# A change to a kernel

A Trainium2 kernel in raw Bass. Each change is traced through the code before it is run; then its result is given, and at the end why.

## The inputs

The reference program's inputs, by name, type and shape:

~~~text
x: float32 [16, 64, 512]
ctx_4096: float32 [16, 64, 512]
fside_Bx32xSxS2_0: float32 [16, 32, 64, 64]
mask_1x1xSxS2_ff0: float32 [1, 1, 64, 64]
mask_BxSxS2_bk0: bool [16, 64, 64]
L0_xattn_q_proj_w: float32 [4096, 512]
L0_xattn_k_proj_w: float32 [1024, 512]
L0_xattn_v_proj_w: float32 [1024, 512]
L0_xattn_o_proj_w: float32 [512, 4096]
L0_xattn_q_norm_w: float32 [128]
L0_xattn_k_norm_w: float32 [128]
L0_ffn_weight: float32 [512, 512]
L0_ffn_bias: float32 [512]
L0_ffn_gate_w: float32 [8, 512]
L0_ffn_in_channel_scale: float32 [8, 512]
L0_ffn_out_channel_scale: float32 [8, 512]
L1_xattn_Wq: float32 [512, 512]
L1_xattn_bq: float32 [512]
L1_xattn_Wk: float32 [512, 512]
L1_xattn_bk: float32 [512]
L1_ffn_W_base: float32 [512, 512]
L1_ffn_b_base: float32 [512]
L1_ffn_enc0: float32 [32, 512]
L1_ffn_enc1: float32 [8, 512]
L1_ffn_coefs0: float32 [3, 512, 32]
L1_ffn_coefs1: float32 [3, 512, 8]
L1_ffn_mask0: bool [3, 512, 32]
L1_ffn_mask1: bool [3, 512, 8]
L2_xattn_Wq: float32 [512, 4096]
L2_xattn_Wk: float32 [512, 4096]
L2_xattn_Wv: float32 [512, 4096]
L2_xattn_Wo: float32 [4096, 512]
L2_ffn_W_base: float32 [512, 512]
L2_ffn_b_base: float32 [512]
L2_ffn_W_gate: float32 [8, 512]
L2_ffn_W_thr: float32 [512]
L2_ffn_b_thr: float32 [1]
L2_ffn_A_w: float32 [8, 16, 512]
L2_ffn_B_w: float32 [8, 512, 16]
L3_xattn_Wq: float32 [512, 4096]
L3_xattn_Wk: float32 [512, 512]
L3_xattn_Wv: float32 [512, 512]
L3_xattn_Wo: float32 [4096, 512]
L3_ffn_W_base: float32 [512, 512]
L3_ffn_b_base: float32 [512]
L3_ffn_W_router: float32 [8, 512]
L3_ffn_A: float32 [8, 16, 512]
L3_ffn_B: float32 [8, 512, 16]
~~~

## The kernel

This version passes the check below. Parts that the changes do not touch are left out, as marked.

~~~python
import math
from contextlib import ExitStack
import concourse.bass as bass
from concourse import mybir
FP32 = mybir.dt.float32
FP16 = mybir.dt.float16
BF16 = mybir.dt.bfloat16
U8 = mybir.dt.uint8
U32 = mybir.dt.uint32
ALU = mybir.AluOpType
ACT = mybir.ActivationFunctionType
AX = mybir.AxisListType
RMAX = bass.bass_isa.ReduceOp.max
P = 128
B, S, D = 16, 64, 512
TOK = B * S
TILES = TOK // P
KC = D // P
HG = 4
# ... lines 20 to 29 left out
R40 = 40
def at(t, per, plus):
    if isinstance(t, int):
        return per * t + plus
    r, d = t
    return r * (2 * per) + (per * d + plus)
class Signal:
    def __init__(self, sem, base=0):
        self.sem, self.base = sem, base
    def by(self, value):
        if isinstance(value, int):
            value = max(value, 0)
        return self.sem, value + self.base
class Chain:
    def __init__(self, signal):
        self.own, self.sem, self.count, self.base, self.per = signal, signal.sem, 0, 0, 0
    def next(self, t=0):
        self.count += 1
        return self.own.by(at(t, self.per, self.base + self.count) if self.per else self.base + self.count)
    def start_periods(self, first, per):
        self.base, self.per, self.count = self.base + self.count - first * per, per, 0
    def next_period(self, check=True):
        assert not check or self.count == self.per, (self.count, self.per)
        self.count = 0
    def end_periods(self, t):
        self.base, self.per = self.base + self.per * t, 0
# ... lines 56 to 59 left out
def parity(t):
    return (t if isinstance(t, int) else t[1]) % 2
class Attention:
    CHAIN = {"dve": {0: 0, 2: 16, 3: 8}, "pool": {0: 23, 2: 17, 3: 12}}
    def __init__(self, k, layer, dram, before, before_count):
        self.k, self.layer, self.dram = k, layer, dram
        self.before, self.before_count = before, before_count
        self.tiles = {0: ["Q0", "Q1", "Q2", "Q3", "K0", "V0"],
                      2: [f"{w}{h}" for w in "QKV" for h in range(4)],
                      3: [f"Q{h}" for h in range(4)]}[layer]
# ... lines 70 to 76 stand in the diff
                 "turned", "turned_hi", "turned_lo", "mixed", "mixed_hi", "mixed_lo", "outp", "xadd",
                 "stat", "rstd", "xn", "xt", "xt_hi", "xt_lo", "dve", "pool"]
        names += {0: ["k_tot", "k_rs", "k_n", "k_nhi", "k_nlo", "q_tot", "q_rs"],
                  2: ["bias0", "bias1", "bias_sum", "masks"],
                  3: ["kv", "kv_hi", "kv_lo", "ctx_in", "ctx_hi", "ctx_lo", "kv_scale"]}[layer]
        self.misc_per = self.NK + (6 if layer == 0 else 0)
# ... lines 83 to 85 left out
        totals |= dict.fromkeys(("misc", "misc_read"), self.NP + 7 * self.misc_per + 1 + (6 if layer == 0 else 0))
        totals |= dict.fromkeys(("proj", "proj_hi", "proj_lo"), 16 * self.NT)
        totals |= dict.fromkeys(("xn", "xt", "xt_hi", "xt_lo"), TILES)
        totals |= dict.fromkeys(("scores", "top", "exped", "rinv", "probs", "turned", "turned_hi", "turned_lo",
# ... lines 90 to 95 stand in the diff
        out, tile, misc = [], 0, 0
        for slot in range(8):
            b = slot - 4
# ... lines 99 to 108 left out
            normed = slot % 4 if self.layer == 0 and t != 8 else None
# ... lines 110 to 122 left out
            if squared is not None:
                out.append(("w_squares", squared))
            if ok(b - 1):
# ... lines 126 to 134 stand in the diff
            if ok(b - 2):
                out.append(("mix", b - 2))
            if normed == 2:
                out.append(("k_rms", slot // 4))
            if made is not None:
                out.append(("w_convert", made))
            if ok(b - 3):
# ... lines 142 to 147 stand in the diff
        if chain:
            chain.start_periods(1, per)
        with eng.Fori(0, 3) as r:
            for d in (1, 2):
                emit((r, d), self.events(None))
                if chain:
                    chain.next_period()
        emit(7, self.events(7))
        if chain:
            chain.next_period(False)
        emit(8, self.events(8))
        if chain:
            chain.end_periods(8)
    def group(self, t, b):
        return (parity(t) + b // 8) % 2
    def slab(self, kind, par, part):
        k = self.k
        if kind == "o":
            return k.wo[:, par, part]
        if kind == "q" or self.layer == 2:
            return k.wproj[:, "qkv".index(kind), par, part]
        if self.layer == 0:
            return k.wsmall[:, "qkv".index(kind) - 1, par, part]
        return k.wproj[:, 0, 1, part] if kind == "k" else k.wo[:, 1, part]
    def raw(self, j, kind):
        if self.layer == 0 and kind in "kv":
            return self.k.raw[:, j % 2, 0:512].rearrange("p (c n) -> p c n", c=KC)
# ... lines 175 to 198 stand in the diff
        def bias(t, b):
            if isinstance(t, int):
                n = 8 * t + b
                src = self.dram["bias"][n]
                free = n - 1
            else:
                n = at(t, 8, b)
                src = self.dram["bias"][bass.ds(n, 1)].rearrange("o p n -> (o p) n")
                free = at(t, 8, b - 1)
            sp.wait_ge(*s["biased"].by(free))
            sp.dma_start(k.bias_in[:, b % 2, :], src).then_inc((s["bias0"], s["bias1"])[b % 2].sem, 16)
        def emit(t, events):
            kinds = {7: 1, 8: 0}.get(t, self.NK) if isinstance(t, int) else self.NK
            for slot in range(8):
                if self.layer == 2 and (not isinstance(t, int) or 0 <= 8 * t + slot - 4 < UNITS):
                    bias(t, slot - 4)
# ... lines 215 to 246 stand in the diff
            for h in range(4):
                act.activation(k.hid_ctx(0, h), k.ctx_in_view(h), ACT.Copy,
                               scale=k.joint[:, 0:1]).then_inc(s["ctx_hi"].sem, 1)
        for t in range(TILES):
            act.wait_ge(*s["xt"].by(t + 1))
            if self.layer == 3:
                act.activation(k.hid_lat(0, t), bank[t % 2][:, :].rearrange("p (c b n) -> p c b n", c=KC, b=2),
                               ACT.Copy).then_inc(s["xt_hi"].sem, 1)
# ... lines 255 to 262 left out
        def emit(t, events):
            for e in events:
                if e[0] == "w_squares":
                    n, kind = e[1], self.kinds[e[1]]
                    jl = self.NP + n + self.NK * parity(t)
                    if kind == "o":
                        par, free = parity(t), (s["outp"], at(t, 8, -7))
                        if self.layer == 3 and par:
                            act.wait_ge(*s["kv"].by(32))
                    else:
                        par, free = 1 - parity(t), (s["proj"], at(t, 2 * self.NT, 0))
                        if self.layer == 3:
# ... lines 275 to 285 stand in the diff
                    count = at(t, 2 * self.NT, m + 1)
                    src = bank[m % 2][:, :]
# ... lines 288 to 307 left out
                elif e[0] == "k_turn":
                    _, misc, part = e
# ... lines 310 to 315 left out
                    act.activation(k.qrow[:, :], bank[7][:, :], ACT.Copy).then_inc(s["misc_read"].sem, 1)
# ... lines 317 to 354 left out
    def mix_dst(self, b, part):
        a = self.k.A[:, b % 2, part, :]
# ... lines 357 to 372 stand in the diff
            for c in range(KC):
                ins = pe.transpose(bank[t % 2][:, c * P:(c + 1) * P], k.Sm[:, t % 2, c * P:(c + 1) * P], k.ident[:, :])
            ins.then_inc(s["xt"].sem, 1)
        pe.wait_ge(*s["xt_lo"].by(TILES))
        if self.layer == 3:
            pe.wait_ge(*s["w_lo"].by(2))
            pe.wait_ge(*s["ctx_lo"].by(4))
            for m in range(32):
# ... lines 381 to 391 left out
                ins.then_inc(s["kv"].sem, 1)
            pe.wait_ge(*s["kv_lo"].by(32))
        def emit(t, events):
            par = parity(t)
# ... lines 396 to 403 stand in the diff
                    if m == 0:
                        pe.wait_ge(*s["w_lo"].by(at(t, self.NK, self.NP - (self.layer != 3))))
                    if name == "V0":
                        pe.wait_ge(*s["w_lo"].by(at(t, self.NK, self.NP)))
# ... lines 408 to 417 left out
                    for c in range(KC):
# ... lines 419 to 421 left out
                        else:
# ... lines 423 to 426 left out
                            else:
                                src = k.xt if kind == "q" else k.ct
# ... lines 429 to 437 left out
                    ins.then_inc(s["misc"].sem, 1)
# ... lines 439 to 446 left out
                    ins.then_inc(s["misc"].sem, 1)
# ... lines 448 to 453 left out
                    ins.then_inc(s["misc"].sem, 1)
# ... lines 455 to 521 left out
    def keys3(self, t, b, i, b2):
# ... lines 523 to 525 left out
        return self.k.kt3[:, i, bass.ds(kvh, 1), bat, :].rearrange("p o n -> p (o n)")
    def values3(self, t, b, i, b2):
        kvh, bat = self.kvh(t, b), 2 * (b % 8) + b2
# ... lines 529 to 553 stand in the diff
               .then_inc(s["masks"].sem, 1)
        if self.layer == 3:
            dve.wait_ge(*s["kv_scale"].by(1))
            for h in range(4):
                dve.wait_ge(*s["ctx_hi"].by(h + 1))
                dve.scalar_tensor_tensor(out=k.hid_ctx(1, h), in0=k.ctx_in_view(h),
                                         scalar=k.joint[:, 0:1], in1=k.hid_ctx(0, h),
                                         op0=ALU.mult, op1=ALU.subtract).then_inc(s["ctx_lo"].sem, 1)
# ... lines 562 to 583 left out
        if self.layer == 3:
            for m in range(32):
                dve.wait_ge(*s["kv_hi"].by(m + 1))
                dve.tensor_tensor(k.kv3(m, 1), bank[m % 2][:, :], k.kv3(m, 0), ALU.subtract).then_inc(s["kv_lo"].sem, 1)
        def emit(t, events):
            par = parity(t)
# ... lines 590 to 599 stand in the diff
                    name = self.tiles[m - self.NT * part]
# ... lines 601 to 631 left out
                    dve.tensor_copy(k.peak[:, 5:6], k.peak[:, 4:5]).then_inc(s["misc_read"].sem, 1)
# ... lines 633 to 640 left out
                    dve.tensor_copy(k.qtot2[:, :], k.qtot[:, :]).then_inc(s["misc_read"].sem, 1)
# ... lines 642 to 699 left out
                elif e[0] == "mix":
                    b = e[1]
                    dve.wait_ge(*s["mixed_hi"].by(at(t, 8, b + 1)))
                    dve.tensor_tensor(self.mix_dst(b, 1), self.mix_src(), self.mix_dst(b, 0),
                                      ALU.subtract).then_inc(s["mixed_lo"].sem, 1)
                elif e[0] == "out":
# ... lines 706 to 708 left out
# ... lines 709 to 773 stand in the diff
            par = parity(t)
            for e in events:
                if e[0] == "w_sum":
                    _, n, misc = e
                    kind = self.kinds[n]
                    pp = par if kind == "o" else 1 - par
                    pool.wait_ge(*(s["xadd"] if kind == "o" else s["top"]).by(at(t, 8, -7 if kind == "o" else -3 if self.layer == 0 else 0)))
# ... lines 781 to 787 stand in the diff
                    pool.wait_ge(*s["k_n"].by(at(t, 2, part)))
                    tt(k.krs[:, :], k.ktot[:, :], k.c_mhalf.broadcast_to([P, 4]), ALU.pow, t, s["k_rs"])
                elif e[0] == "q_turn":
                    _, misc, part = e
                    pool.wait_ge(*s["misc_read"].by(at(t, self.misc_per, self.NP + misc + 1)))
# ... lines 793 to 795 left out
                elif e[0] == "scores" and self.layer == 2:
# ... lines 797 to 800 left out
                    mask = k.mask2[:, pair:pair + 1, :].broadcast_to([P, HG, S])
                    tt(bias, bias, mask, ALU.add, t, s["bias_sum"])
                elif e[0] == "rinv":
                    b = e[1]
                    pool.wait_ge(*s["rinv"].by(at(t, 8, b + 1)))
# ... lines 806 to 816 stand in the diff
        eng.wait_ge(*self.before.by(self.before_count))
    def pool_front(self, pool):
        k, s = self.k, self.s
        pool.wait_ge(*s["stat"].by(1))
        pool.tensor_tensor(k.rstd[:, :], k.var[:, :], k.c_mhalf.broadcast_to([P, 8]), ALU.pow).then_inc(s["rstd"].sem, 1)
# ... lines 822 to 861 left out
        self.osc = v(14208, [2, D])
# ... lines 863 to 865 left out
        for dst, src in ((self.w[:, :, :], d["w"]), (self.gate[:, :, :], d["gate"]), (self.ics, d["ics"]),
                         (self.ocs, d["ocs"]), (self.bias[:, :], d["bias"].partition_broadcast(P))):
            sp.dma_start(dst, src).then_inc(s["w"].sem, 16)
    def pool(self, pool):
        self.begin(pool)
        self.pool_front(pool)
        pool.wait_ge(*self.s["w"].by(80))
        self.pool_bias(pool, self.bias[:, :])
    def act(self, act):
        k, s, bank = self.k, self.s, self.k.bank
# ... lines 876 to 892 left out
        k, s, bank = self.k, self.s, self.k.bank
        self.begin(dve)
        ch = Chain(s["dve"])
# ... lines 896 to 917 left out
        k, s, bank = self.k, self.s, self.k.bank
# ... lines 919 to 967 left out
        for dst, src in ((self.ctx_t[:, :, :], d["ctx_t"]), (self.wk[:, :, :], d["wk"]), (self.b[:, 0:4], d["bk"]),
                         (self.wq[:, :, :], d["wq"]), (self.b[:, 4:8], d["bq"]), (self.ctx, d["ctx"])):
            sp.dma_start(dst, src).then_inc(s["w"].sem, 16)
    def pool(self, pool):
        k, s = self.k, self.s
        self.begin(pool)
        self.pool_front(pool)
        for j in range(2):
            pool.wait_ge(*s["rinv"].by(j + 1))
            E = k.E[:, j, :].rearrange("p (h n) -> p h n", h=HG)
            pool.tensor_tensor(E, E, bc(k.rinv[:, j, :], P), ALU.mult).then_inc(s["probs"].sem, 1)
    def act(self, act):
        k, s, bank = self.k, self.s, self.k.bank
# ... lines 981 to 1003 left out
        k, s, bank = self.k, self.s, self.k.bank
        self.begin(dve)
        ch = Chain(s["dve"])
# ... lines 1007 to 1023 left out
        k, s, bank = self.k, self.s, self.k.bank
# ... lines 1025 to 1058 left out
class FourierFFN(Front):
    def __init__(self, k, before, count, dram):
# ... lines 1061 to 1072 stand in the diff
        for dst, src in ((self.co[:, :, :, :], d["co"]), (self.mask, d["mask"]), (self.f[:, :, :], d["f"]),
# ... lines 1074 to 1083 stand in the diff
        act.wait_ge(*s["g"].by(1))
        act.activation(self.g[0:R40, :], bank[2][0:R40, :], ACT.Copy, scale=0.5).then_inc(s["g_s"].sem, 1)
        self.act_front(act)
        act.wait_ge(*s["one"].by(1))
# ... lines 1088 to 1093 stand in the diff
        ch = Chain(s["dve"])
        dve.wait_ge(*s["w"].by(96))
        dve.tensor_tensor(self.co[:, :, :, :], self.co[:, :, :, :], self.mask, ALU.mult).then_inc(ch.sem, 1)
        dve.wait_ge(*ch.next())
        dve.tensor_tensor(self.ws[:, :, :], self.co[:, :, 0, :], self.co[:, :, 1, :], ALU.add).then_inc(ch.sem, 1)
        dve.wait_ge(*ch.next())
        dve.tensor_tensor(self.ws[:, :, :], self.ws[:, :, :], self.co[:, :, 2, :], ALU.add).then_inc(s["ws"].sem, 1)
        self.dve_front(dve, ch)
# ... lines 1102 to 1107 stand in the diff
        pe.wait_ge(*s["w"].by(96))
        pe.wait_ge(*s["ws"].by(1))
# ... lines 1110 to 1113 left out
        for h in range(2):
# ... lines 1115 to 1118 left out
            ins.then_inc(s["et"].sem, 1)
        pe.wait_ge(*s["g_s"].by(1))
        for t in range(TILES):
            pe.wait_ge(*s["x"].by(t - 1))
            pe.wait_ge(*s["et_s"].by(t // 4 + 1))
            out = bank[5 + t % 2][:, :]
# ... lines 1125 to 1130 stand in the diff
                         before, count, dram)
        self.layer, self.G = layer, 9 if layer == 2 else 8
        v = k.view
        self.w = v(8192, [KC, D])
        self.gate = v(10240, [KC, self.G])
# ... lines 1136 to 1144 stand in the diff
        self.bthr, self.iota = v(next(cols), [1]), v(next(cols), [8])
    def sp(self, sp):
        self.begin(sp)
# ... lines 1148 to 1150 left out
        if self.layer == 2:
# ... lines 1152 to 1157 stand in the diff
                sp.wait_ge(*s["x"].by(t + 1))
                sp.dma_start(d["out"][t * P:(t + 1) * P, :], self.k.x[:, t, :]).then_inc(s["out"].sem, 16)
            sp.wait_ge(*s["out"].by(16 * TILES))
    def all_loads(self):
        return 96 if self.layer == 2 else 80
    def pool(self, pool):
        k, s = self.k, self.s
        self.begin(pool)
        if self.layer == 3:
            for e in range(E8):
                ins = pool.memset(self.iota[:, e:e + 1], float(e))
            ins.then_inc(s["iota"].sem, 1)
# ... lines 1170 to 1175 stand in the diff
        self.act_front(act)
# ... lines 1177 to 1179 left out
            act.activation(self.e9[:, 0:8], self.z9[:, 0:8], ACT.Exp).then_inc(s["ex"].sem, 1)
# ... lines 1181 to 1189 stand in the diff
        col = lg[:, :, 8:9].rearrange("p t o -> p (t o)")
        z9, thr = self.z9[:, 0:8], self.thr[:, :]
        dve.wait_ge(*s["lg"].by(1))
        dve.tensor_scalar(z9, col, self.bthr[:, 0:1], -1.0, ALU.add, ALU.mult).then_inc(ch.sem, 1)
# ... lines 1194 to 1196 left out
        dve.tensor_scalar(self.p1[:, :], self.e9[:, 0:8], 1.0, None, ALU.add).then_inc(ch.sem, 1)
# ... lines 1198 to 1264 left out
    def dve(self, dve):
        k, s, bank = self.k, self.s, self.k.bank
        self.begin(dve)
        ch = Chain(s["dve"])
# ... lines 1269 to 1271 left out
        for q in range(2):
            dve.wait_ge(*s["h"].by(q + 1))
            g = self.g2[:, q * 32:q * 32 + 32]
            dve.tensor_tensor(self.hw[:, q * 4:q * 4 + 4, :].rearrange("p t (e r) -> p (t e) r", e=E8),
                              bank[3 + q][:, :].rearrange("p (m r) -> p m r", r=R16), bc(g, R16), ALU.mult)\
               .then_inc(s["hw"].sem, 1)
        for t in range(TILES):
# ... lines 1279 to 1284 stand in the diff
        self.pe_front(pe)
# ... lines 1286 to 1298 left out
                ins.then_inc(s["h"].sem, 1)
# ... lines 1300 to 1306 stand in the diff
            for c in range(KC):
                pe.matmul(out, k.xtf[:, c, t * P:(t + 1) * P], self.w[:, c, :], start=c == 0, stop=False)
# ... lines 1309 to 1314 stand in the diff
        names = ["x", "ctx", "ctx_t", "norms", "mask", "fill", "rows", "peak", "factor", "c_hi", "c_lo",
# ... lines 1316 to 1318 left out
    def sp(self, sp):
        k, s, d = self.k, self.s, self.dram
        sp.dma_start(self.ctx[:, :, :], d["ctx"]).then_inc(s["ctx"].sem, 16)
# ... lines 1322 to 1328 left out
            sp.dma_start(k.mask0[rows, rows], d["mask"]).then_inc(s["mask"].sem, 16)
# ... lines 1330 to 1332 left out
        ch = Chain(s["act"])
# ... lines 1334 to 1352 left out
        ch = Chain(s["dve"])
# ... lines 1354 to 1366 left out
    def pool(self, pool):
        k, s = self.k, self.s
        ch = Chain(s["pool"])
        pool.memset(k.ones[:, :], 1.0)
        pool.memset(k.select[:, :, :], 0.0).then_inc(ch.sem, 1)
        pool.wait_ge(*ch.next())
        for h in range(HG):
            pool.memset(k.select[:, h, h:h + 1], 1.0)
        for i, v in enumerate((-0.5, 0.5, C_W, 1.0 / C_W, EPS, SCALE, C_X, 1.0 / C_X, C_N, SCALE / C_N, 1e-30)):
            pool.memset(k.consts[:, i:i + 1], v)
        pool.memset(k.ident[:, :], 0.0).then_inc(ch.sem, 1)
        pool.wait_ge(*ch.next())
        pool.affine_select(out=k.ident[:, :], in_=k.ident[:, :], compare_op=ALU.not_equal, fill=1.0,
                           base=0, pattern=[[-1, P]], channel_multiplier=1).then_inc(ch.sem, 1)
        pool.wait_ge(*ch.next())
        def tt(o, a, b, op):
            pool.tensor_tensor(o, a, b, op).then_inc(ch.sem, 1)
            pool.wait_ge(*ch.next())
        tiny = k.consts[:, 10:11]
        pool.wait_ge(*s["rows"].by(1))
        pool.partition_all_reduce(k.peak[:, 1:2], k.peak[:, 0:1], P, RMAX).then_inc(ch.sem, 1)
        pool.wait_ge(*ch.next())
        tt(k.peak[:, 1:2], k.peak[:, 1:2], tiny, ALU.add)
        tt(k.s_c[:, 0:1], k.peak[:, 1:2], k.c_mhalf, ALU.pow)
        tt(k.inv_c[:, 0:1], k.peak[:, 1:2], k.c_half, ALU.pow)
        tt(k.inv_c[:, 0:1], k.inv_c[:, 0:1], k.consts[:, 7:8], ALU.mult)
        pool.tensor_tensor(k.s_c[:, 0:1], k.s_c[:, 0:1], k.consts[:, 6:7], ALU.mult).then_inc(s["factor"].sem, 1)
        pool.wait_ge(*s["wq"].by(1))
        pool.partition_all_reduce(k.peak[:, 3:4], k.peak[:, 2:3], P, RMAX).then_inc(ch.sem, 1)
        pool.wait_ge(*ch.next())
        tt(k.peak[:, 3:4], k.peak[:, 3:4], tiny, ALU.add)
        tt(k.small[:, 10:11], k.peak[:, 3:4], k.c_mhalf, ALU.pow)
        tt(k.small[:, 10:11], k.small[:, 10:11], k.consts[:, 8:9], ALU.mult)
        tt(k.wqk[:, 0:1], k.wqk[:, 0:1], k.small[:, 10:11], ALU.mult)
        tt(k.kscale[:, 0:1], k.peak[:, 3:4], k.c_half, ALU.pow)
        pool.tensor_tensor(k.kscale[:, 0:1], k.kscale[:, 0:1], k.consts[:, 9:10], ALU.mult).then_inc(s["wfac"].sem, 1)
# ... lines 1403 to 1405 left out
        def sb(name, shape, dt=FP32):
# ... lines 1407 to 1433 left out
        self.raw = sb("raw", [P, 2, 2048])
# ... lines 1435 to 1437 left out
        self.mask_u8, self.mask2 = sb("mask_u8", [P, TILES, S], U8), sb("mask2", [P, TILES, S])
        self.mask0, self.blocks = sb("mask0", [P, P]), sb("blocks", [P, P])
        self.ident, self.ones = sb("ident", [P, P]), sb("ones", [P, P])
        self.consts, self.small = sb("consts", [P, 16]), sb("small", [P, 16])
        c = lambda i: self.consts[:, i:i + 1]
        self.c_mhalf, self.c_half, self.c_cw, self.c_icw, self.c_eps, self.c_scale = (c(i) for i in range(6))
        for_all = lambda name, n: sb(name, [P, n])
        self.w_ss, self.w_tot, self.w_scale = for_all("w_ss", 2), for_all("w_tot", 2), for_all("w_scale", 2)
        self.inv = [for_all(f"inv_{w}", 2) for w in "qkvo"]
        self.qk, self.osc, self.eps_q, self.eps_k = (for_all(n, 2) for n in ("qk", "osc", "eps_q", "eps_k"))
        self.s_c, self.inv_c, self.joint = for_all("s_c", 1), for_all("inv_c", 1), for_all("joint", 2)
        self.wqk, self.kscale, self.peak = for_all("wqk", 1), for_all("kscale", 1), for_all("peak", 8)
        self.tmp_t, self.rows = for_all("tmp", 1), for_all("rows", 8)
        self.tmp = self.tmp_t[:, 0:1]
# ... lines 1452 to 1455 left out
        self.bank = [ctx.enter_context(nc.psum_tensor(f"bank{i}", [P, 512], FP32)) for i in range(8)]
# ... lines 1457 to 1512 left out
def build(nc, d, out):
    with ExitStack() as ctx:
# ... lines 1515 to 1519 left out
        f1 = FourierFFN(k, x1.s["x"], TILES, d["f1"])
        a2 = Attention(k, 2, d["a2"], f1.s["x"], TILES)
# ... lines 1522 to 1527 stand in the diff
        @block.sync
        def _(sp):
# ... lines 1530 to 1567 left out
        return nc.dram_tensor(name, a.shape, mybir.dt.from_np(a.dtype), kind="ExternalInput").ap()
# ... lines 1569 to 1603 left out
    co = np.concatenate([i["L1_ffn_coefs0"], i["L1_ffn_coefs1"]], axis=2)
# ... lines 1605 to 1623 left out
~~~

## The check

Each version is built for the chip and then run in the instruction-level simulator with its race detector on. The run must end, and the outputs must be finite and agree with the reference within bounds. A version can fail by a data race, a semaphore race, a deadlock, NaN or inf, wrong values, a read of memory that it has not written, or a refusal by the build. The simulator fills memory that was never written with NaN and refuses most reads of bytes that still belong to an earlier tile. The race detector takes semaphore waits and drains, with what follows from them, as order. Queue order serves between TensorE's matmuls and transposes, except in the row-tile case below; on another engine it does not order a compute instruction's write after an earlier compute instruction's read, whatever the distance. It also counts as data races, when nothing orders them, two engines on one PSUM bank and 32-partition quadrant, reads included; two matmuls from different row tiles of one tiling mode into one bank and quadrant; and two Pool instructions in which different Q7 cores both read or both write the same 16 partitions, the cores being counted from each operand's start partition. A wait on an engine's compute instruction covers its earlier compute instructions. Most reads of SBUF or PSUM bytes last written under another tensor's name are refused, padding included.

## Change 1, to the kernel above

~~~diff
--- before.py
+++ after.py
@@ -70,7 +70,7 @@
         self.NT = len(self.tiles)
         self.per_slot = {6: [2, 2, 1, 1], 12: [3] * 4, 4: [1] * 4}[self.NT]
         self.pre = ["q", "k", "v"] if layer != 3 else ["k", "v", "q"]
-        self.kinds = ["o", "q", "k", "v"] if layer != 3 else ["o", "q"]
+        self.kinds = {0: ["o", "k", "q", "v"], 2: ["o", "q", "k", "v"], 3: ["o", "q"]}[layer]
         self.NP, self.NK = len(self.pre), len(self.kinds)
         names = ["raw0", "raw1", "w_ss", "w_tot", "w_scale", "w_hi", "w_lo", "misc", "misc_read",
                  "proj", "proj_hi", "proj_lo", "scores", "biased", "top", "exped", "rinv", "probs",
@@ -90,6 +90,8 @@
                                  "mixed", "mixed_hi", "mixed_lo", "outp", "xadd"), UNITS)
         totals |= {"biased": 0 if layer == 3 else UNITS}
         self.s = k.signals(f"a{layer}", names, totals)
+        self.own = Chain(self.s["pool"])
+        self.ahead = layer != 0
     def events(self, t):
         ok = lambda b: t is None or 0 <= 8 * t + b < UNITS
         kinds = {7: 1, 8: 0}.get(t, self.NK)
@@ -126,9 +128,6 @@
                 out.append(("turn", b - 1))
             if todo:
                 out.append(("tile", todo.pop(0), slot // 4))
-            if normed == 2:
-                out.append(("q_sum", misc, slot // 4))
-                misc += 1
             if normed == 3:
                 out.append(("k_turn", misc, slot // 4))
                 misc += 1
@@ -142,6 +141,9 @@
                 out.append(("out", b - 3))
             if todo:
                 out.append(("tile", todo.pop(0), slot // 4))
+            if normed == 2:
+                out.append(("q_sum", misc, slot // 4))
+                misc += 1
         return out
     def periods(self, eng, emit, chain=None, per=0):
         emit(0, self.events(0))
@@ -175,24 +177,27 @@
         return self.k.raw[:, j % 2, :].rearrange("p (c n) -> p c n", c=KC)
     def xt(self, part, c, lo, n):
         return self.k.xt[:, part, c, lo:lo + n]
+    def load(self, sp, kind, g, j, free):
+        k, s = self.k, self.s
+        sp.wait_ge(*s["w_lo"].by(free))
+        src = self.dram[kind]
+        if kind in "kv" and self.layer == 3:
+            src = src[0]
+        elif isinstance(g, int):
+            src = src[g]
+        else:
+            src = src[bass.ds(g, 1)].rearrange("o p n -> (o p) n")
+        dst = k.raw[:, j % 2, 0:src.shape[-1]]
+        sp.dma_start(dst, src).then_inc((s["raw0"], s["raw1"])[j % 2].sem, 16)
+    def sp_ahead(self, sp):
+        if self.layer == 2:
+            sp.dma_start(self.k.mask_u8[:, :, :], self.dram["mask"]).then_inc(self.s["masks"].sem, 16)
+        for j, kind in enumerate(self.pre):
+            self.load(sp, kind, 0, j, j - 1)
     def sp(self, sp):
         k, s = self.k, self.s
-        raws = (s["raw0"], s["raw1"])
-        def load(kind, g, j, free):
-            sp.wait_ge(*s["w_lo"].by(free))
-            src = self.dram[kind]
-            if kind in "kv" and self.layer == 3:
-                src = src[0]
-            elif isinstance(g, int):
-                src = src[g]
-            else:
-                src = src[bass.ds(g, 1)].rearrange("o p n -> (o p) n")
-            dst = k.raw[:, j % 2, 0:src.shape[-1]]
-            sp.dma_start(dst, src).then_inc(raws[j % 2].sem, 16)
-        if self.layer == 2:
-            sp.dma_start(k.mask_u8[:, :, :], self.dram["mask"]).then_inc(s["masks"].sem, 16)
-        for j, kind in enumerate(self.pre):
-            load(kind, 0, j, j - 1)
+        if not self.ahead:
+            self.sp_ahead(sp)
         if self.layer == 3:
             sp.wait_ge(*self.before.by(self.before_count))
             sp.dma_start(k.ctx_in[:, :, :], self.dram["ctx_t"]).then_inc(s["ctx_in"].sem, 16)
@@ -215,32 +220,37 @@
                 if slot % 2 == 0 and slot // 2 < kinds:
                     n, kind = slot // 2, self.kinds[slot // 2]
                     g = at(t, 1, 0 if kind == "o" else 1)
-                    load(kind, g, self.NP + self.NK * 0 + n + (self.NK * parity(t)),
+                    self.load(sp, kind, g, self.NP + self.NK * 0 + n + (self.NK * parity(t)),
                          at(t, self.NK, self.NP + n - 1))
         self.periods(sp, emit)
+    def squares(self, act, kind, j, par, raw_count, free=None):
+        s = self.s
+        if free:
+            act.wait_ge(*free[0].by(free[1]))
+        act.wait_ge(*(s["raw0"], s["raw1"])[j % 2].by(raw_count))
+        junk = self.slab(kind, par, 0).bitcast(BF16)
+        act.activation(junk, self.raw(j, kind), ACT.Square,
+                       accum_out=self.k.w_ss[:, j % 2:j % 2 + 1]).then_inc(s["w_ss"].sem, 1)
+    def high(self, act, kind, j, par, count):
+        act.wait_ge(*self.s["w_scale"].by(count))
+        act.activation(self.slab(kind, par, 0), self.raw(j, kind), ACT.Copy,
+                       scale=self.k.w_scale[:, j % 2:j % 2 + 1]).then_inc(self.s["w_hi"].sem, 1)
+    def squares_ahead(self, act, j):
+        self.squares(act, self.pre[j], j, 0, 16 * (j // 2 + 1))
+    def high_ahead(self, act, j):
+        self.high(act, self.pre[j], j, 0, j + 1)
+    def act_ahead(self, act):
+        self.squares_ahead(act, 0)
+        for j in range(self.NP):
+            if j + 1 < self.NP:
+                self.squares_ahead(act, j + 1)
+            self.high_ahead(act, j)
     def act(self, act):
         k, s = self.k, self.s
-        raws = (s["raw0"], s["raw1"])
         bank = k.bank
         act.wait_ge(*self.before.by(self.before_count))
-        def squares(kind, j, par, raw_count, free=None):
-            if free:
-                act.wait_ge(*free[0].by(free[1]))
-            act.wait_ge(*raws[j % 2].by(raw_count))
-            junk = self.slab(kind, par, 0).bitcast(BF16)
-            act.activation(junk, self.raw(j, kind), ACT.Square,
-                           accum_out=k.w_ss[:, j % 2:j % 2 + 1]).then_inc(s["w_ss"].sem, 1)
-        def convert(kind, j, par, count):
-            act.wait_ge(*s["w_scale"].by(count))
-            act.activation(self.slab(kind, par, 0), self.raw(j, kind), ACT.Copy,
-                           scale=k.w_scale[:, j % 2:j % 2 + 1]).then_inc(s["w_hi"].sem, 1)
-        def pre_squares(j):
-            squares(self.pre[j], j, 0, 16 * (j // 2 + 1))
-        for j in range(self.NP):
-            if j >= 1:
-                convert(self.pre[j - 1], j - 1, 0, j)
-            pre_squares(j)
-        convert(self.pre[-1], self.NP - 1, 0, self.NP)
+        if not self.ahead:
+            self.act_ahead(act)
         if self.layer == 3:
             act.wait_ge(*s["ctx_in"].by(16))
             act.wait_ge(*s["kv_scale"].by(1))
@@ -275,11 +285,11 @@
                             act.wait_ge(*s["kv"].by(32))
                     if self.NK % 2 == 0:
                         raw_count = at(t, 8 * self.NK, 16 * ((self.NP + n) // 2 + 1))
-                    squares(kind, jl, par, raw_count, free)
+                    self.squares(act, kind, jl, par, raw_count, free)
                 elif e[0] == "w_convert":
                     n, kind = e[1], self.kinds[e[1]]
                     par = parity(t) if kind == "o" else 1 - parity(t)
-                    convert(kind, self.NP + n + self.NK * parity(t), par, at(t, self.NK, self.NP + n + 1))
+                    self.high(act, kind, self.NP + n + self.NK * parity(t), par, at(t, self.NK, self.NP + n + 1))
                 elif e[0] == "tile":
                     _, m, part = e
                     name = self.tiles[m - self.NT * part]
@@ -357,16 +367,20 @@
         if self.layer == 3:
             return a.rearrange("p (h b n) -> p b h n", b=2, h=HG)
         return a
+    def sum_squares(self, pe, j, ss_count, free):
+        k, s = self.k, self.s
+        pe.wait_ge(*s["misc_read"].by(free))
+        pe.wait_ge(*s["w_ss"].by(ss_count))
+        pe.matmul(k.bank[7][:, 0:1], k.ones[:, :], k.w_ss[:, j % 2:j % 2 + 1],
+                  start=True, stop=True).then_inc(s["misc"].sem, 1)
+    def sum_ahead(self, pe, j):
+        self.sum_squares(pe, j, j + 1, j)
     def pe(self, pe):
         k, s, bank = self.k, self.s, self.k.bank
         pe.wait_ge(*self.before.by(self.before_count))
-        def w_sum(j, ss_count, free):
-            pe.wait_ge(*s["misc_read"].by(free))
-            pe.wait_ge(*s["w_ss"].by(ss_count))
-            pe.matmul(bank[7][:, 0:1], k.ones[:, :], k.w_ss[:, j % 2:j % 2 + 1],
-                      start=True, stop=True).then_inc(s["misc"].sem, 1)
-        for j in range(self.NP):
-            w_sum(j, j + 1, j)
+        if not self.ahead:
+            for j in range(self.NP):
+                self.sum_ahead(pe, j)
         for t in range(TILES):
             pe.wait_ge(*s["xn"].by(t + 1))
             pe.wait_ge(*s["xt_lo"].by(t - 1))
@@ -396,8 +410,8 @@
             for e in events:
                 if e[0] == "w_sum":
                     _, n, misc = e
-                    w_sum(self.NP + n + self.NK * par, at(t, self.NK, self.NP + n + 1),
-                          at(t, self.misc_per, self.NP + misc))
+                    self.sum_squares(pe, self.NP + n + self.NK * par, at(t, self.NK, self.NP + n + 1),
+                                     at(t, self.misc_per, self.NP + misc))
                 elif e[0] == "tile":
                     _, m, part = e
                     name = self.tiles[m - self.NT * part]
@@ -529,25 +543,29 @@
         if isinstance(kvh, int):
             return self.k.v3[:, i, bat, kvh, :]
         return self.k.v3[:, i, bat, bass.ds(kvh, 1), :].rearrange("p o n -> p (o n)")
+    def total(self, dve, j, count):
+        k, s = self.k, self.s
+        dve.wait_ge(*s["misc"].by(count))
+        dve.tensor_scalar(k.w_tot[:, j % 2:j % 2 + 1], k.bank[7][:, 0:1], 1e-30, None, ALU.add)\
+           .then_inc(s["misc_read"].sem, 1)
+    def low(self, dve, kind, j, par, count):
+        dve.wait_ge(*self.s["w_hi"].by(count))
+        dve.scalar_tensor_tensor(out=self.slab(kind, par, 1), in0=self.raw(j, kind),
+                                 scalar=self.k.w_scale[:, j % 2:j % 2 + 1], in1=self.slab(kind, par, 0),
+                                 op0=ALU.mult, op1=ALU.subtract).then_inc(self.s["w_lo"].sem, 1)
+    def total_ahead(self, dve, j):
+        self.total(dve, j, j + 1)
+    def low_ahead(self, dve, j):
+        self.low(dve, self.pre[j], j, 0, j + 1)
     def dve(self, dve):
         k, s, bank = self.k, self.s, self.k.bank
         ch = Chain(s["dve"])
         dve.wait_ge(*self.before.by(self.before_count))
-        def total(count):
-            dve.wait_ge(*s["misc"].by(count))
-        def w_total(j, count):
-            dve.wait_ge(*s["misc"].by(count))
-            dve.tensor_scalar(k.w_tot[:, j % 2:j % 2 + 1], bank[7][:, 0:1], 1e-30, None, ALU.add)\
-               .then_inc(s["misc_read"].sem, 1)
-        def low(kind, j, par, count):
-            dve.wait_ge(*s["w_hi"].by(count))
-            dve.scalar_tensor_tensor(out=self.slab(kind, par, 1), in0=self.raw(j, kind),
-                                     scalar=k.w_scale[:, j % 2:j % 2 + 1], in1=self.slab(kind, par, 0),
-                                     op0=ALU.mult, op1=ALU.subtract).then_inc(s["w_lo"].sem, 1)
         k.ln_stats(dve, ch, s)
-        for j in range(self.NP):
-            w_total(j, j + 1)
-            low(self.pre[j], j, 0, j + 1)
+        if not self.ahead:
+            for j in range(self.NP):
+                self.total_ahead(dve, j)
+                self.low_ahead(dve, j)
         if self.layer == 2:
             dve.wait_ge(*s["masks"].by(16))
             dve.tensor_scalar(k.mask2[:, :, :], k.mask_u8[:, :, :], -1.0, LARGE, ALU.add, ALU.mult)\
@@ -590,10 +608,10 @@
             for e in events:
                 if e[0] == "w_sum":
                     _, n, misc = e
-                    w_total(self.NP + n + self.NK * par, at(t, self.misc_per, self.NP + misc + 1))
+                    self.total(dve, self.NP + n + self.NK * par, at(t, self.misc_per, self.NP + misc + 1))
                 elif e[0] == "w_convert":
                     n, kind = e[1], self.kinds[e[1]]
-                    low(kind, self.NP + n + self.NK * par, par if kind == "o" else 1 - par,
+                    self.low(dve, kind, self.NP + n + self.NK * par, par if kind == "o" else 1 - par,
                         at(t, self.NK, self.NP + n + 1))
                 elif e[0] == "tile":
                     _, m, part = e
@@ -709,65 +727,74 @@
                     dve.scalar_tensor_tensor(out=k.x[:, pair, :], in0=bank[6][:, :], scalar=k.osc[:, g:g + 1],
                                              in1=k.x[:, pair, :], op0=ALU.mult, op1=ALU.add).then_inc(s["xadd"].sem, 1)
         self.periods(dve, emit, ch, self.CHAIN["dve"][self.layer])
-    def pool(self, pool):
-        k, s = self.k, self.s
-        ch = Chain(s["pool"])
-        pool.wait_ge(*self.before.by(self.before_count))
-        def tt(out, a, b, op, t=0, sem=None):
-            ins = pool.tensor_tensor(out, a, b, op)
-            if sem is None:
-                ins.then_inc(ch.sem, 1)
-                pool.wait_ge(*ch.next(t))
+    def tt(self, pool, out, a, b, op, t=0, sem=None):
+        if sem is None:
+            pool.tensor_tensor(out, a, b, op).then_inc(self.own.sem, 1)
+            pool.wait_ge(*self.own.next(t))
+        else:
+            pool.tensor_tensor(out, a, b, op).then_inc(sem.sem, 1)
+    def scales(self, pool, kind, j, par, count, t=0):
+        k, s = self.k, self.s
+        def tt(*args):
+            self.tt(pool, *args)
+        pool.wait_ge(*s["misc_read"].by(count))
+        i = slice(j % 2, j % 2 + 1)
+        tot, sc = k.w_tot[:, i], k.w_scale[:, i]
+        kp = slice(par, par + 1)
+        inv = k.inv["qkvo".index(kind)][:, kp]
+        tt(sc, tot, k.c_mhalf, ALU.pow, t)
+        tt(inv, tot, k.c_half, ALU.pow, t)
+        tt(inv, inv, k.c_icw, ALU.mult, t)
+        last = lambda: tt(sc, sc, k.c_cw, ALU.mult, t, s["w_scale"])
+        if self.layer == 0 and kind in "qk":
+            tt(k.tmp, sc, k.c_cw, ALU.mult, t)
+            if kind == "k":
+                tt(k.tmp, k.tmp, k.s_c[:, 0:1], ALU.mult, t)
+            tt(k.tmp, k.tmp, k.tmp, ALU.mult, t)
+            tt((k.eps_q if kind == "q" else k.eps_k)[:, kp], k.tmp, k.c_eps, ALU.mult, t)
+        if self.layer == 2 and kind == "k":
+            tt(k.tmp, inv, k.inv[0][:, kp], ALU.mult, t)
+            tt(k.tmp, k.tmp, k.inv_c[:, 0:1], ALU.mult, t)
+            tt(k.qk[:, kp], k.tmp, k.c_scale, ALU.mult, t)
+        if self.layer == 3 and kind == "q":
+            tt(k.tmp, inv, k.inv[1][:, 0:1], ALU.mult, t)
+            tt(k.tmp, k.tmp, k.joint[:, 1:2], ALU.mult, t)
+            tt(k.tmp, k.tmp, k.joint[:, 1:2], ALU.mult, t)
+            tt(k.qk[:, kp], k.tmp, k.c_scale, ALU.mult, t)
+        if kind == "o":
+            if self.layer == 3:
+                tt(k.tmp, inv, k.inv[2][:, 0:1], ALU.mult, t)
+                tt(k.osc[:, kp], k.tmp, k.joint[:, 1:2], ALU.mult, t)
             else:
-                ins.then_inc(sem.sem, 1)
-        def scales(kind, j, par, count, t=0):
-            pool.wait_ge(*s["misc_read"].by(count))
-            i = slice(j % 2, j % 2 + 1)
-            tot, sc = k.w_tot[:, i], k.w_scale[:, i]
-            kp = slice(par, par + 1)
-            inv = k.inv["qkvo".index(kind)][:, kp]
-            tt(sc, tot, k.c_mhalf, ALU.pow, t)
-            tt(inv, tot, k.c_half, ALU.pow, t)
-            tt(inv, inv, k.c_icw, ALU.mult, t)
-            last = lambda: tt(sc, sc, k.c_cw, ALU.mult, t, s["w_scale"])
-            if self.layer == 0 and kind in "qk":
-                tt(k.tmp, sc, k.c_cw, ALU.mult, t)
-                if kind == "k":
-                    tt(k.tmp, k.tmp, k.s_c[:, 0:1], ALU.mult, t)
-                tt(k.tmp, k.tmp, k.tmp, ALU.mult, t)
-                tt((k.eps_q if kind == "q" else k.eps_k)[:, kp], k.tmp, k.c_eps, ALU.mult, t)
-            if self.layer == 2 and kind == "k":
-                tt(k.tmp, inv, k.inv[0][:, kp], ALU.mult, t)
-                tt(k.tmp, k.tmp, k.inv_c[:, 0:1], ALU.mult, t)
-                tt(k.qk[:, kp], k.tmp, k.c_scale, ALU.mult, t)
-            if self.layer == 3 and kind == "q":
-                tt(k.tmp, inv, k.inv[1][:, 0:1], ALU.mult, t)
-                tt(k.tmp, k.tmp, k.joint[:, 1:2], ALU.mult, t)
-                tt(k.tmp, k.tmp, k.joint[:, 1:2], ALU.mult, t)
-                tt(k.qk[:, kp], k.tmp, k.c_scale, ALU.mult, t)
-            if kind == "o":
-                if self.layer == 3:
-                    tt(k.tmp, inv, k.inv[2][:, 0:1], ALU.mult, t)
-                    tt(k.osc[:, kp], k.tmp, k.joint[:, 1:2], ALU.mult, t)
-                else:
-                    tt(k.tmp, inv, k.inv[2][:, kp], ALU.mult, t)
-                    tt(k.osc[:, kp], k.tmp, k.inv_c[:, 0:1], ALU.mult, t)
-            last()
+                tt(k.tmp, inv, k.inv[2][:, kp], ALU.mult, t)
+                tt(k.osc[:, kp], k.tmp, k.inv_c[:, 0:1], ALU.mult, t)
+        last()
+    def pool_ahead(self, pool):
+        k, s = self.k, self.s
+        def tt(*args):
+            self.tt(pool, *args)
         if self.layer == 3:
             a, b = k.joint[:, 0:1], k.joint[:, 1:2]
-            pool.tensor_scalar(a, k.s_c[:, 0:1], 1.0, None, ALU.min).then_inc(ch.sem, 1)
-            pool.wait_ge(*ch.next())
+            pool.tensor_scalar(a, k.s_c[:, 0:1], 1.0, None, ALU.min).then_inc(self.own.sem, 1)
+            pool.wait_ge(*self.own.next())
             tt(b, a, k.c_mhalf, ALU.pow)
             tt(b, b, b, ALU.mult, 0, s["kv_scale"])
+        for j, kind in enumerate(self.pre):
+            pool.wait_ge(*s["w_lo"].by(j - 1))
+            self.scales(pool, kind, j, 0, j + 1)
+    def pool(self, pool):
+        k, s = self.k, self.s
+        def tt(*args):
+            self.tt(pool, *args)
+        pool.wait_ge(*self.before.by(self.before_count))
+        if not self.ahead:
+            self.pool_ahead(pool)
         pool.wait_ge(*s["stat"].by(1))
         if self.layer == 3:
             tt(k.rstd[:, :], k.var[:, :], k.c_mhalf.broadcast_to([P, 8]), ALU.pow)
             tt(k.rstd[:, :], k.rstd[:, :], k.joint[:, 0:1].broadcast_to([P, 8]), ALU.mult, 0, s["rstd"])
         else:
             tt(k.rstd[:, :], k.var[:, :], k.c_mhalf.broadcast_to([P, 8]), ALU.pow, 0, s["rstd"])
-        for j, kind in enumerate(self.pre):
-            pool.wait_ge(*s["w_lo"].by(j - 1))
-            scales(kind, j, 0, j + 1)
         if self.layer == 2:
             pool.wait_ge(*s["masks"].by(17))
         def emit(t, events):
@@ -781,7 +808,7 @@
                     if kind != "o" and self.layer == 3:
                         pool.wait_ge(*s["exped"].by(at(t, 8, 0)))
                     pool.wait_ge(*s["w_lo"].by(at(t, self.NK, self.NP + n - 1)))
-                    scales(kind, self.NP + n + self.NK * par, pp, at(t, self.misc_per, self.NP + misc + 1), t)
+                    self.scales(pool, kind, self.NP + n + self.NK * par, pp, at(t, self.misc_per, self.NP + misc + 1), t)
                 elif e[0] == "k_rms":
                     part = e[1]
                     pool.wait_ge(*s["k_tot"].by(at(t, 2, part + 1)))
@@ -806,11 +833,12 @@
                     E = k.E[:, b % 2, :].rearrange("p (h n) -> p h n", h=HG)
                     r = k.rinv[:, b % 2, :].rearrange("p (h o) -> p h o", o=1).broadcast_to([P, HG, P])
                     tt(E, E, r, ALU.mult, t, s["probs"])
-        self.periods(pool, emit, ch, self.CHAIN["pool"][self.layer])
+        self.periods(pool, emit, self.own, self.CHAIN["pool"][self.layer])
 class Front:
     NAMES = ["stat", "rstd", "xn", "xt", "xt_s", "dve", "pool", "act", "w", "x"]
     def __init__(self, k, name, names, before, before_count, dram):
         self.k, self.dram, self.before, self.before_count = k, dram, before, before_count
+        self.follower = None
         totals = {"stat": 1, "rstd": 1, "xn": TILES, "xt": TILES, "xt_s": TILES, "x": TILES, "xb": TILES}
         self.s = k.signals(name, self.NAMES + names, totals)
     def begin(self, eng):
@@ -1061,12 +1089,12 @@
         super().__init__(k, "f1", ["masked", "ws", "g", "g_s", "et", "et_s", "one", "main"], before, count, dram)
         v = k.view
         self.w, self.f = v(8192, [KC, D]), v(10240, [KC, D])
-        self.enc = v(12288, [KC, R40])
-        self.co = v(12448, [KC, 3, R40])
-        self.mask = v(12928, [120]).bitcast(U8).rearrange("p (c e r) -> p c e r", c=KC, e=3)
-        self.ws = v(13536, [KC, R40])
-        self.g = v(13696, [D])[0:R40 + 1]
-        self.et = v(14208, [TOK])[0:R40 + 1]
+        self.enc = v(14336, [KC, R40])
+        self.co = v(14496, [KC, 3, R40])
+        self.mask = v(14976, [120]).bitcast(U8).rearrange("p (c e r) -> p c e r", c=KC, e=3)
+        self.ws = v(15136, [KC, R40])
+        self.g = v(19456, [D])[0:R40 + 1]
+        self.et = v(18432, [TOK])[0:R40 + 1]
     def sp(self, sp):
         self.begin(sp)
         d, s = self.dram, self.s
@@ -1074,10 +1102,12 @@
                          (self.enc[:, :, :], d["enc"]), (self.w[:, :, :], d["w"]),
                          (self.g[R40:R40 + 1, :], d["bias"])):
             sp.dma_start(dst, src).then_inc(s["w"].sem, 16)
+        self.follower.sp_ahead(sp)
     def pool(self, pool):
         self.begin(pool)
         pool.memset(self.et[:, :], 1.0).then_inc(self.s["one"].sem, 1)
         self.pool_front(pool)
+        self.follower.pool_ahead(pool)
     def act(self, act):
         k, s, bank = self.k, self.s, self.k.bank
         self.begin(act)
@@ -1088,6 +1118,7 @@
         for h in range(2):
             act.wait_ge(*s["et"].by(h + 1))
             act.activation(self.et[0:R40, h * 512:(h + 1) * 512], bank[3 + h][0:R40, :], ACT.Copy).then_inc(s["et_s"].sem, 1)
+        self.follower.act_ahead(act)
     def dve(self, dve):
         k, s, bank = self.k, self.s, self.k.bank
         self.begin(dve)
@@ -1102,6 +1133,11 @@
         for t in range(TILES):
             dve.wait_ge(*s["main"].by(t + 1))
             dve.tensor_tensor(k.x[:, t, :], k.x[:, t, :], bank[5 + t % 2][:, :], ALU.add).then_inc(s["x"].sem, 1)
+            if self.follower and t // 2 < self.follower.NP:
+                if t % 2 == 0:
+                    self.follower.total_ahead(dve, t // 2)
+                else:
+                    self.follower.low_ahead(dve, t // 2)
     def pe(self, pe):
         k, s, bank = self.k, self.s, self.k.bank
         self.begin(pe)
@@ -1125,6 +1161,8 @@
             for c in range(KC):
                 pe.matmul(out, k.xtf[:, c, t * P:(t + 1) * P], self.w[:, c, :], start=c == 0, stop=False)
             pe.matmul(out, self.et[:, t * P:(t + 1) * P], self.g, start=False, stop=True).then_inc(s["main"].sem, 1)
+            if self.follower and t % 2 == 0 and t // 2 < self.follower.NP:
+                self.follower.sum_ahead(pe, t // 2)
 class AdapterFFN(Front):
     def __init__(self, k, layer, before, count, dram):
         super().__init__(k, f"f{layer}", ["xb", "lg", "top", "ex", "iota", "h", "hw", "ht", "ht_s", "main", "out"],
@@ -1136,9 +1174,9 @@
         self.a = v(10304, [KC, P])
         self.bm = v(10816, [D])
         self.bias = v(11328, [D])
-        self.hw = v(11840, [TILES, P])
-        self.ht = v(12864, [2, P])
-        cols = iter(range(13312, 15000, 80))
+        self.hw = v(18432, [TILES, P])
+        self.ht = v(16384, [2, P])
+        cols = iter(range(16640, 18400, 80))
         self.z9, self.e9, self.z, self.e, self.g2, self.m8, self.oh = (v(next(cols), [72]) for _ in range(7))
         self.idx, self.idf = v(next(cols), [64]), v(next(cols), [64])
         self.nm, self.sm, self.thr, self.p1, self.p2 = (v(next(cols), [8]) for _ in range(5))
@@ -1152,6 +1190,8 @@
             loads.append((self.bthr[:, :], d["bthr"].partition_broadcast(P)))
         for dst, src in loads:
             sp.dma_start(dst, src).then_inc(s["w"].sem, 16)
+        if self.follower:
+            self.follower.sp_ahead(sp)
         self.loads = 16 * len(loads)
         if self.layer == 3:
             for t in range(TILES):
@@ -1170,6 +1210,8 @@
         self.pool_front(pool)
         pool.wait_ge(*s["w"].by(self.all_loads()))
         self.pool_bias(pool, self.bias[:, :])
+        if self.follower:
+            self.follower.pool_ahead(pool)
     def act(self, act):
         k, s, bank = self.k, self.s, self.k.bank
         self.begin(act)
@@ -1181,9 +1223,13 @@
         else:
             act.activation(self.e[:, 0:8], self.z[:, 0:8], ACT.Exp).then_inc(s["ex"].sem, 2)
         for t in range(TILES):
+            if self.follower and t % 2 == 0 and t // 2 < self.follower.NP:
+                self.follower.squares_ahead(act, t // 2)
             act.wait_ge(*s["ht"].by(t + 1))
             act.wait_ge(*s["main"].by(t - 1))
-            act.activation(self.ht[:, t % 2, :], bank[2 + 5 * (t % 2)][:, 0:P], ACT.Copy).then_inc(s["ht_s"].sem, 1)
+            act.activation(self.ht[:, t % 2, :], bank[t % 2][:, 0:P], ACT.Copy).then_inc(s["ht_s"].sem, 1)
+            if self.follower and t % 2 and t // 2 < self.follower.NP:
+                self.follower.high_ahead(act, t // 2)
     def gates2(self, dve, ch):
         k, s = self.k, self.s
         lg = k.bank[2][:, 0:72].rearrange("p (t e) -> p t e", e=9)
@@ -1279,6 +1325,11 @@
             dve.wait_ge(*s["main"].by(t + 1))
             dve.wait_ge(*s["xb"].by(t + 1))
             dve.tensor_tensor(k.x[:, t, :], k.x[:, t, :], bank[5 + t % 2][:, :], ALU.add).then_inc(s["x"].sem, 1)
+            if self.follower and t // 2 < self.follower.NP:
+                if t % 2 == 0:
+                    self.follower.total_ahead(dve, t // 2)
+                else:
+                    self.follower.low_ahead(dve, t // 2)
     def pe(self, pe):
         k, s, bank = self.k, self.s, self.k.bank
         self.begin(pe)
@@ -1300,7 +1351,7 @@
         def turn(t):
             pe.wait_ge(*s["hw"].by(t // 4 + 1))
             pe.wait_ge(*s["ht_s"].by(t - 1))
-            pe.transpose(bank[2 + 5 * (t % 2)][:, 0:P], self.hw[:, t, :], k.ident[:, :]).then_inc(s["ht"].sem, 1)
+            pe.transpose(bank[t % 2][:, 0:P], self.hw[:, t, :], k.ident[:, :]).then_inc(s["ht"].sem, 1)
         for t in range(TILES):
             out = bank[5 + t % 2][:, :]
             pe.wait_ge(*s["x"].by(t - 1))
@@ -1309,6 +1360,8 @@
             turn(t)
             pe.wait_ge(*s["ht_s"].by(t + 1))
             pe.matmul(out, self.ht[:, t % 2, :], self.bm[:, :], start=False, stop=True).then_inc(s["main"].sem, 1)
+            if self.follower and t % 2 == 0 and t // 2 < self.follower.NP:
+                self.follower.sum_ahead(pe, t // 2)
 class Setup:
     def __init__(self, k, dram):
         self.k, self.dram = k, dram
@@ -1522,6 +1575,7 @@
         f2 = AdapterFFN(k, 2, a2.s["xadd"], UNITS, d["f2"])
         a3 = Attention(k, 3, d["a3"], f2.s["x"], TILES)
         d["f3"]["out"] = out
+        f1.follower, f2.follower = a2, a3
         f3 = AdapterFFN(k, 3, a3.s["xadd"], UNITS, d["f3"])
         blocks = [setup, a0, f0, x1, f1, a2, f2, a3, f3]
         block = ctx.enter_context(nc.Block())
~~~

### Trace

1. Hunks in order.
- Layer 0 `kinds` becomes o,k,q,v.
- `own` Chain and `ahead` flag are added (true for layers 2 and 3).
- `q_sum` moves to the slot's end.
- `load`/`sp_ahead`: raw, raw0/raw1, masks.
- `squares`/`high`/`act_ahead`: w_ss, slabs, w_hi. squares(j+1) now precedes high(j).
- `sum_squares`/`sum_ahead`: bank 7, misc.
- `total`/`low`: w_tot, misc_read, w_lo.
- Pool `tt`/`scales`/`pool_ahead`: w_scale, inv, qk, tmp, joint. rstd now follows the scales.
- `follower` on Front.
- f1 views move to 14336..15296 and 18432..19968.
- Follower calls are added in f1.
- Adapter `hw`, `ht` and `cols` move to 16384..19456.
- ht turns move from banks 2 and 7 to banks 0 and 1, with follower calls added.
- f1 is followed by a2, f2 by a3.

2. Layer 0 order: does Q0 at m == 0 still find its weight? The wait is `at(t, self.NK, self.NP - 1)`. For t=1 this is 4+2 = 6. Six w_lo are pre's q,k,v plus o,k,q. q is included and v is not, and V0 has its own wait of 7. raw for k is 512 wide on both the load side (`src.shape[-1]`) and the `raw()` side. `jl` follows n on every engine. The k scale goes to column 1-par, after `top` 8t-3. The last k_rms of the previous group is at slot 6 of its own period. No stale q or k appears.

3. `q_sum` move: misc is handed out in emission order. Between the old and new places only `k_turn` takes a number, and it needs normed == 3, while q_sum needs 2. The numbers are unchanged, and all engines walk the same list. The q_sum bodies are left out.

4. ACT order with three pre slabs: sq0, sq1, high0, sq2, high1, high2. Can sq2 overwrite w_ss column 0 before PE reads it? high0 waited for w_scale 1. That follows misc_read 1, which follows misc 1, the matmul that read column 0. Closed. sq2 needs raw0 at 32. The load j=2 waits for w_lo 1, and low0 has then finished with raw 0. high(j) over sq(j)'s junk: w_scale j+1 follows w_ss j+1, so this same-engine overwrite has a semaphore path.

5. Pool: scales(2) rewrites w_scale column 0, read by high0 and low0. `s["w_lo"].by(j - 1)` = 1 covers both. total(2) rewrites w_tot column 0, which scales(0) read. DVE has then passed low1, which needs w_hi 2, hence w_scale 2. Closed.

6. Layer 0, not ahead: Pool now runs the scales before waiting for stat. DVE runs ln_stats, then totals and lows. This would hang only if ln_stats waited on rstd. Its body is left out, but its semaphore is `stat`, and the printed layer 0 Pool code waits stat first and only then makes rstd, with xn coming later. PE's sums precede the xn waits. No cycle is seen.

7. f1/a2 by hand.
- SP issues the f1 loads, the mask, raw0 and raw1, then waits for w_lo 1.
- ACT after et_s: sq0 gives w_ss 1.
- PE t=0: main 1, sum 0 (misc_read 0, w_ss 1) gives misc 1.
- DVE t=0: x 1, total 0 gives misc_read 1.
- Pool after rstd: scales 0 gives w_scale 1. ACT high0 gives w_hi 1.
- PE t=1 needs x 0. DVE t=1: x 2, low0 gives w_lo 1. SP loads raw0 to 32.
- PE t=2: x 1, sum 1 (misc_read 1, w_ss 2). DVE t=3: low1.
- PE t=4: sum 2 (misc_read 2, w_ss 3). DVE t=5: low2. At t=6 and 7, t//2 = 3 is not below NP = 3, so there are no calls.
Everything advances.

8. f2/a3: ACT t=0 does sq0 before waiting for ht 1. PE turns, main 1, then sum 0 on w_ss 1. ACT t=1 does ht_s 2, then high0 on w_scale 1. Pool reaches scales 0 after pool_bias, and DVE has total 0 at t=0. PE t=2 needs x 1. ACT t=4's sq2 needs raw0 32, from w_lo 1 at DVE t=1. ACT t=7 has t//2 = 3, no call. No cycle. The last ht at t=7 needs x 6, which DVE gives after low2 at t=5.

9. Banks: sums use bank 7. f1 uses 2, 3/4, 5/6. f2 uses 2, 3/4, 5/6 and now 0/1 for turns. turn(0) into bank 0 must follow the front's evacuation. The gate matmuls ahead of it read `k.xtf` for every tile and every c, made from those evacuations; the exact wait line is left out. Bank 7: sum j waits misc_read j, so DVE and PE never meet there, as the Trainium skill's PSUM page requires per bank and quadrant.

10. Semaphores: Signal carries a base, and `by` clamps a negative count to base. So load j=0 waits for every earlier w_lo of that name. a2's Pool chain begins after f1's Pool code in the same queue, with its own `Chain`. `own` continues from pool_ahead into `periods`, so start_periods sees the right count.

11. Slab addresses: are the ahead slabs clear of the live FFN views? Each slab part is KC*D fp16, 1024 words, so a parity is 2048 words and a kind 4096. The moves fit wproj at 12288. Then a2's q,k,v at parity 0 are 12288..14336, 16384..18432 and 20480..22528. f1's new views lie in 14336..15296 and 18432..19968, both parity 1. For a3, q is 12288..14336 and k is 14336..16384. f2's views are 8192..11840, ht 16384..16640, cols to 16640+21*80+72 = 18392, and hw 18432..19456. None touches those.

12. a3's "v" goes to `k.wo[:, 1, part]`. Does it meet f2's gate, a, bm, bias at 10240..11840? If wo were at 8192, sq1 at t=2 would overwrite bm, which PE reads until t=7. The line that places wo is left out, so this stays an open risk and not a finding.

13. Other shared state: joint, qk, inv, tmp, w_scale are written by Pool in f2 after begin waited for a2's xadd 64; their readers feed those adds. mask_u8 is first used in a2, behind masks 16. In f1, et is memset (`one`) before ACT writes rows 0..39, at the new address too.

14. Forecast: no printed line gives a cycle, an unordered access or a bank conflict. The riskiest new access is ACT's square into a3's v slab during f2. The printed lines do not close it; the moved views look chosen around the ahead slabs. If it fails, a data race there comes first. A pass is somewhat more likely.

Verdict before the run: it passes the check (chance of passing: 58 in 100).

### Result

The version passed the check.

## Why change 1 passed

A near version failed with a data race:

~~~text
RaceCondition: Single-core race (core 0)
READ(m_arena) without proper synchronization with prior op WRITE(m_arena) which is Activation instruction #1511, but this READ is only synchronized with Activation instructions through #1509.
Prior Instruction I-2644 : ACT Activation wait:S[raw0]>=544 out=[dt.bfloat16@m_arena_set+24576:[[49152, 128], [1, 2048]], dt.float32@m_w_ss_set:[[2, 128], [1, 1]]] in=[dt.float32@m_raw_set:[[4096, 128], [1, 2048]], 0, 1, 0] func=ActivationFunctionType.Square  update:S[w_ss]++1
[cut]
~~~

From that version to this one:

~~~diff
--- before.py
+++ after.py
@@ -1175,5 +1175,5 @@
         self.bm = v(10816, [D])
         self.bias = v(11328, [D])
-        self.hw = v(11840, [TILES, P])
+        self.hw = v(18432, [TILES, P])
         self.ht = v(16384, [2, P])
         cols = iter(range(16640, 18400, 80))
~~~

The easiest place to break is the region that f2 shares with the slabs a3 fills early. At t = 4, f2's ACT runs `squares_ahead(act, 2)`, whose junk goes to `self.slab("q", 0, 0)`. It does this before waiting for `ht` 5, so nothing orders the write against f2's read of `hw` tile 4; the reads of tiles 0 to 3 are covered by the `ht` 4 that ACT waited for at t = 3.

The near version's message fits. Its write starts at bf16 element 24576, which is word 12288, and is 2048 elements long, so it covers words 12288 to 13312. Its wait, `S[raw0]>=544`, is a base of 512 (16 raw0 loads of 16 in a0, and the same in a2) plus the 32 of a3's third slab.

There `hw` was `v(11840, [TILES, P])`, words 11840 to 12864, so tiles 4 to 7 and part of tile 3 lay inside the write. The reader is cut from the message; likely it is PE's `pe.transpose(..., self.hw[:, t, :], ...)`, which waits for `hw` t//4+1 and `ht_s` t-1. By t = 4 PE has also waited for `ht_s` 4, but that ACT copy comes before the square.

`self.hw = v(18432, [TILES, P])` puts `hw` at words 18432 to 19456, outside that write. The rule comes from the check and the message: two engines' accesses to the same bytes, one of them a write, need semaphore waits or drains, or what follows from them, to order them. For an ACT write and a read in SBUF, as here, address separation removes the need for that order.

On a chip. No chip run of this version is shown, and a pass in the simulator leaves that open.

The trace in hindsight. The forecast was right. Step 11 decided it, by adding up the q slab, 12288 to 14336, against `hw` at 18432 to 19456. The message confirms the guessed start of 12288.

Step 8 is false where it says x 6 is what "DVE gives after low2 at t=5": `x` 6 is incremented by the add at t = 5, before `low_ahead(dve, 2)`.

Step 12 left a3's v slab open because the placement of `wo` is left out, and step 14 ranked it riskiest. The pass settles that no race was met there. Steps 3, 6 and 9 also leaned on left-out lines (the q_sum bodies, `ln_stats`, the front's evacuation). The near version's fault lay at the q slab.

To carry over. When a stage starts writing the next stage's buffers early in a shared arena, add up each early write's range, scratch output included, against every view the current stage still reads.
